# A change to a kernel

A Trainium2 kernel in Tile. Each change is traced through the code before it is run; then its result is given, and at the end why.

## The kernel

This version passes the check below. Parts that the changes do not touch are left out, as marked.

~~~python
from contextlib import ExitStack
import concourse.bass as bass
import concourse.tile as tile
from concourse import mybir
from concourse.bass import ds
from concourse.masks import make_identity
from concourse._compat import with_exitstack
F32 = mybir.dt.float32
I32 = mybir.dt.int32
AF = mybir.ActivationFunctionType
ALU = mybir.AluOpType
AX = mybir.AxisListType
PSUM = bass.MemoryType.PSUM
DRAM = bass.MemoryType.DRAM
P = 128
D = 128
GT = 8
GE = GT * P
W = 128
WG = 512
GL = 4
# ... lines 22 to 28 stand in the diff
    batches = []
    n0 = 0
    while n0 < n_nodes:
        nt = min(NB, (n_nodes - n0) // P)
        rows = P if nt else n_nodes - n0
        nt = max(nt, 1)
        batches.append((n0, rows, nt))
        n0 += rows * nt
    return batches
def last_groups(n_nodes, n_edges):
    ng = -(-n_edges // GE)
    ends = [n0 + rows * nt for n0, rows, nt in batches_of(n_nodes)]
    return [min(ng - 1, -(-(end * n_edges // n_nodes + SLACK) // GE)) for end in ends]
def starts_needed(n_nodes, n_edges):
    ng = -(-n_edges // GE)
    need = [0] * ng
    for (n0, rows, nt), e in zip(batches_of(n_nodes), last_groups(n_nodes, n_edges)):
        for g in range(e + 1, ng):
            need[g] = n0 + rows * nt
    return need
@with_exitstack
def kernel_body(
    ctx: ExitStack,
    tc: tile.TileContext,
    n_edges: int,
    x: bass.AP,
    src_t: bass.AP,
    dst_t: bass.AP,
    ef_t: bass.AP,
    need: bass.AP,
    w_rel_t: bass.AP,
    w_root_t: bass.AP,
    b_rel: bass.AP,
    we1: bass.AP,
    be1: bass.AP,
    we2: bass.AP,
    be2: bass.AP,
    wn1: bass.AP,
    bn1: bass.AP,
    wn2: bass.AP,
    bn2: bass.AP,
    out: bass.AP,
):
    nc = tc.nc
    N = x.shape[0]
    EF = ef_t.shape[0]
    NT = src_t.shape[1]
    NG = NT // GT
    NW = -(-N // WG)
    assert NG <= 512 and N + W <= NW * WG
    batches = batches_of(N)
    ready = last_groups(N, n_edges)
    NBT = len(batches)
    def rows_of(ap, n0, rows, nt):
        return ap[n0 : n0 + rows * nt, :].rearrange("(t p) d -> p t d", p=rows)
    def all_rows(t, rows, nt):
        return t.unsqueeze(1).to_broadcast([P, NB, D])[:rows, :nt, :]
    const = ctx.enter_context(tc.tile_pool(name="const", bufs=1))
    dram = ctx.enter_context(tc.tile_pool(name="dram", bufs=1, space=DRAM))
    def single(shape, name, dtype=F32):
        return const.tile(shape, dtype, name=name)
    h0_d = dram.tile([N, D], F32, name="h0_d")
    h1_d = dram.tile([N, D], F32, name="h1_d")
    agg = single([P, NW * WG], "agg")
    keep = single([P, -(-N // P), D], "keep")
    src_sb = single([P, NT], "src_sb", I32)
    rel = single([P, NG, GT], "rel")
    base_i = single([1, NG], "base_i", I32)
    bad_i = single([1, 1], "bad_i", I32)
    w_root_sb, w_rel_sb = single([D, D], "w_root_sb"), single([D, D], "w_rel_sb")
    we1_sb, we2_sb = single([EF, D], "we1_sb"), single([D, D], "we2_sb")
    wn1_sb, wn2_sb = single([D, D], "wn1_sb"), single([D, D], "wn2_sb")
    be1_sb, bn1_sb = single([D, 1], "be1_sb"), single([D, 1], "bn1_sb")
    be2_sb = single([P, D], "be2_sb")
    b_rel_r, bn2_r = single([1, NB, D], "b_rel_r"), single([1, NB, D], "bn2_r")
    ident, iota = single([P, P], "ident"), single([P, WG], "iota")
    eps, ones_c, ones_r = single([P, 1], "eps"), single([P, 1], "ones_c"), single([1, P], "ones_r")
    with (
        tc.tile_pool(name="fast", bufs=1) as fp,
        tc.tile_pool(name="fast_ps", bufs=1, space=PSUM) as pp,
# ... lines 109 to 142 stand in the diff
            if sem not in sems:
                sems[sem], counts[sem] = tc.alloc_semaphore(f"s_{sem}"), 0
            ins.then_inc(sems[sem], by)
            counts[sem] += by
            return sem, counts[sem]
        def at(engine, *needs):
            best = {}
            for need_ in needs:
                if need_ is not None:
                    best[need_[0]] = max(best.get(need_[0], 0), need_[1])
            for sem, n in best.items():
# ... lines 154 to 201 stand in the diff
            at(V, inc(ins, "dve"))
            for t in range(n):
                ins = V.bn_aggr(mv_[:rows, t, :], st_[:rows, t, :])
            at(A, inc(ins, "dve"))
            ins = A.activation(sd_[:rows, :n], mv_[:rows, :n, 1], AF.Sqrt, bias=eps[:rows])
            return inc(ins, "act")
        def scales(n, rows, mv_, sd_, rs_, nm_, deviations):
            at(V, deviations)
            ins = V.reciprocal(rs_[:rows, :n], sd_[:rows, :n])
            at(V, inc(ins, "dve"))
            ins = V.scalar_tensor_tensor(
                nm_[:rows, :n], mv_[:rows, :n, 0], -1.0, rs_[:rows, :n], op0=ALU.mult, op1=ALU.mult
            )
            return inc(ins, "dve")
        def normalized(h, xr, n, rows, rs_, nm_):
            for t in range(n):
                ins = A.activation(
                    h[:rows, t, :], xr[:rows, t, :], AF.Relu,
# ... lines 220 to 342 stand in the diff
        def node_keep(b):
            n0, rows, nt = batches[b]
            t0 = n0 // P
            at(V, done["h1", b])
            ins = V.tensor_add(keep[:rows, t0 : t0 + nt, :], op[:rows, :nt, :], h1[b % 2][:rows, :nt, :])
            done["keep", b] = inc(ins, "dve")
        def node_hidden(b):
# ... lines 350 to 358 stand in the diff
            t0 = n0 // P
            at(T, done["hid2", b])
            T.matmul(op[:rows, :nt, :], ones_r[:, :rows], bn2_r[:, :nt, :], start=True, stop=False)
            for t in range(nt):
                ins = T.matmul(
                    op[:rows, t, :], hid2[0][:, t * rows : (t + 1) * rows], wn2_sb,
# ... lines 365 to 376 stand in the diff
            ins = S.dma_start(out=dst_i, in_=dst_t.rearrange("p (g t) -> p g t", t=GT))
            done["dst"] = inc(ins, "dst", 16)
            if first < NT:
                ins = S.dma_start(out=src_sb[:, first:], in_=src_t[:, first:])
            done["src", 1] = inc(ins, "src1", 16) if first < NT else done["src", 0]
            done["need"] = inc(S.dma_start(out=need_f, in_=need), "need", 16)
            for t, ap_ in (
                (w_root_sb, w_root_t), (w_rel_sb, w_rel_t), (we1_sb, we1), (we2_sb, we2),
                (wn1_sb, wn1), (wn2_sb, wn2), (be1_sb, be1), (bn1_sb, bn1),
                (be2_sb, be2.to_broadcast([P, D])),
                (b_rel_r, b_rel.unsqueeze(1).to_broadcast([1, NB, D])),
                (bn2_r, bn2.unsqueeze(1).to_broadcast([1, NB, D])),
            ):
                done["const"] = inc(A.dma_start(out=t, in_=ap_), "const", 16)
            ins = G.iota(
                iota, pattern=[[1, WG]], base=0, channel_multiplier=0,
                allow_small_or_imprecise_dtypes=True,
            )
            done["iota"] = inc(ins, "pool")
            at(G, inc(G.memset(ident, 0.0), "pool"))
            ins = G.affine_select(
                out=ident, in_=ident, compare_op=ALU.not_equal, fill=1.0, base=0,
                pattern=[[-1, P]], channel_multiplier=1,
            )
            done["ident"] = inc(ins, "pool")
            V.memset(eps, EPS)
            V.memset(ones_c, 1.0)
            done["ones"] = inc(V.memset(ones_r, 1.0), "dve")
            at(A, done["ones"])
            at(V, done["iota"])
            V.tensor_copy(io, iota[:, :W])
            at(V, done["dst"])
            V.tensor_copy(base_i, dst_i[0:1, :, 0])
            ins = V.tensor_copy(base_f, dst_i[0:1, :, 0])
            at(T, inc(ins, "dve"), done["ones"])
            ins = T.matmul(b4[:, :NG], ones_r, base_f, start=True, stop=True)
            base_ps = inc(ins, "pe")
            at(V, base_ps)
            ins = V.tensor_sub(rel, dst_i, b4[:, :NG].unsqueeze(2).to_broadcast([P, NG, GT]))
            done["rel"] = inc(ins, "dve")
            done["agg"] = inc(V.memset(agg, 0.0), "dve")
            def check_a():
                room = keep.rearrange("p t d -> p (t d)")[:, : NT].rearrange("p (g t) -> p g t", t=GT)
                at(V, done["rel"], done["need"])
                ins = V.tensor_scalar(room, rel, 0.0, None, op0=ALU.is_ge)
                at(V, inc(ins, "dve"))
                ins = V.scalar_tensor_tensor(room, rel, float(W), room, op0=ALU.is_lt, op1=ALU.mult)
                at(V, inc(ins, "dve"))
                V.tensor_reduce(inside_n, room, AX.XY, ALU.add)
                ins = V.tensor_tensor(count, base_f, need_f, ALU.is_lt)
                at(V, inc(ins, "dve"))
                ins = V.tensor_reduce(total[:, 1:2], count, AX.X, ALU.add)
                at(T, inc(ins, "dve"))
                ins = T.matmul(b4[0:1, :1], ones_c, inside_n, start=True, stop=True)
                done["inside"] = inc(ins, "pe")
            def check_b():
                at(V, done["inside"])
                ins = V.tensor_scalar(total[:, 0:1], b4[0:1, :1], -1.0, float(n_edges), op0=ALU.mult, op1=ALU.add)
# ... lines 435 to 497 stand in the diff
        tc.tile_pool(name="slow_ps", bufs=1, space=PSUM) as pp,
    ):
        def norm_relu(xt, rows, nt):
            st = sp.tile([P, NB, 6], F32, name="st")
            mv = sp.tile([P, NB, 2], F32, name="mv")
            for t in range(nt):
                nc.vector.bn_stats(st[:rows, t, :], xt[:rows, t, :])
                nc.vector.bn_aggr(mv[:rows, t, :], st[:rows, t, :])
            sd = sp.tile([P, NB], F32, name="sd")
            nc.scalar.activation(sd[:rows, :nt], mv[:rows, :nt, 1], AF.Sqrt, bias=eps[:rows])
            rs = sp.tile([P, NB], F32, name="rs")
            nc.vector.reciprocal(rs[:rows, :nt], sd[:rows, :nt])
            nm = sp.tile([P, NB], F32, name="nm")
            nc.vector.scalar_tensor_tensor(
                nm[:rows, :nt], mv[:rows, :nt, 0], -1.0, rs[:rows, :nt], op0=ALU.mult, op1=ALU.mult
            )
            h = sp.tile([P, NB, D], F32, name="h")
            for t in range(nt):
                nc.scalar.activation(
                    h[:rows, t, :], xt[:rows, t, :], AF.Relu,
                    bias=nm[:rows, t : t + 1], scale=rs[:rows, t : t + 1],
                )
            return h
        def all_edges(h_d, weighted):
            nc.vector.memset(agg, 0.0)
            with tc.For_i(0, NG, 1) as g:
                idx = sp.tile([P, GT], I32, name="idx")
                nc.sync.dma_start(out=idx, in_=src_t[:, ds(g * GT, GT)])
                to_i = sp.tile([P, GT], I32, name="to_i")
                nc.sync.dma_start(out=to_i, in_=dst_t[:, ds(g * GT, GT)])
                to = sp.tile([P, GT], F32, name="to")
                nc.vector.tensor_copy(to, to_i)
                hs = sp.tile([P, GT, D], F32, name="hs")
                for t in range(GT):
                    nc.gpsimd.indirect_dma_start(
                        out=hs[:, t, :], out_offset=None, in_=h_d,
                        in_offset=bass.IndirectOffsetOnAxis(ap=idx[:, t : t + 1], axis=0),
                    )
                if weighted:
                    ef = sp.tile([EF, GE], F32, name="ef")
                    nc.sync.dma_start(out=ef, in_=ef_t[:, ds(g * GE, GE)])
                    for c in range(0, GT, NB):
                        hp = pp.tile([P, NB * P], F32, name="hp")
                        nc.tensor.matmul(
                            hp, we1_sb, ef[:, c * P : (c + NB) * P], start=True, stop=True
                        )
                        hid = sp.tile([P, NB * P], F32, name="hid")
                        nc.scalar.activation(hid, hp, AF.Silu, bias=be1_sb)
                        wp = pp.tile([P, NB, D], F32, name="wp")
                        for t in range(NB):
                            nc.tensor.matmul(
                                wp[:, t, :], hid[:, t * P : (t + 1) * P], we2_sb,
                                start=True, stop=True,
                            )
                        msg = sp.tile([P, NB, D], F32, name="msg")
                        nc.vector.tensor_add(msg, wp, all_rows(be2_sb, P, NB))
                        nc.vector.tensor_mul(hs[:, c : c + NB, :], msg, hs[:, c : c + NB, :])
                for w in range(NW):
                    off = sp.tile([P, GT], F32, name="off")
                    nc.vector.tensor_scalar_add(off, to, float(-w * WG))
                    oh = sp.tile([P, GT, WG], F32, name="oh")
                    nc.vector.tensor_tensor(
                        oh,
                        iota.unsqueeze(1).to_broadcast([P, GT, WG]),
                        off.unsqueeze(2).to_broadcast([P, GT, WG]),
                        ALU.is_equal,
                    )
                    ap = pp.tile([P, WG], F32, name="ap")
                    for t in range(GT):
                        nc.tensor.matmul(
                            ap, hs[:, t, :], oh[:, t, :], start=(t == 0), stop=(t == GT - 1)
                        )
                    part = agg[:, w * WG : (w + 1) * WG]
                    nc.vector.tensor_add(part, part, ap)
        bad = nc.values_load(bad_i[0:1, 0:1], min_val=0, max_val=NT * P + NG)
        with tc.If(bad > 0):
            for n0, rows, nt in batches:
                xt = sp.tile([P, NB, D], F32, name="xt")
                nc.sync.dma_start(out=xt[:rows, :nt, :], in_=rows_of(x, n0, rows, nt))
                h = norm_relu(xt, rows, nt)
                nc.sync.dma_start(out=rows_of(h0_d, n0, rows, nt), in_=h[:rows, :nt, :])
                tp = pp.tile([P, NB, P], F32, name="tp")
                for t in range(nt):
                    nc.tensor.transpose(tp[:, t, :rows], h[:rows, t, :], ident[:rows, :rows])
                hT = sp.tile([P, NB, P], F32, name="hT")
                nc.scalar.copy(hT[:, :nt, :rows], tp[:, :nt, :rows])
                rp = pp.tile([P, NB, D], F32, name="rp")
                nc.tensor.matmul(
                    rp[:rows, :nt, :], ones_r[:, :rows], b_rel_r[:, :nt, :], start=True, stop=False
                )
                for t in range(nt):
                    nc.tensor.matmul(
                        rp[:rows, t, :], hT[:, t, :rows], w_root_sb, start=False, stop=(t == nt - 1)
                    )
                nc.vector.tensor_add(
                    keep[:rows, n0 // P : n0 // P + nt, :], rp[:rows, :nt, :], xt[:rows, :nt, :]
                )
            all_edges(h0_d, False)
            for n0, rows, nt in batches:
                op = pp.tile([P, NB, D], F32, name="op")
                for t in range(nt):
                    s = n0 + t * rows
                    nc.tensor.matmul(
                        op[:rows, t, :], agg[:, s : s + rows], w_rel_sb, start=True, stop=True
                    )
                kt = keep[:rows, n0 // P : n0 // P + nt, :]
                nc.vector.tensor_add(kt, op[:rows, :nt, :], kt)
                h = norm_relu(keep[:, n0 // P : n0 // P + nt, :], rows, nt)
                nc.sync.dma_start(out=rows_of(h1_d, n0, rows, nt), in_=h[:rows, :nt, :])
                nc.vector.tensor_add(kt, kt, h[:rows, :nt, :])
            all_edges(h1_d, True)
            for n0, rows, nt in batches:
                m = rows * nt
                hp = pp.tile([P, NB * P], F32, name="hp")
                nc.tensor.matmul(hp[:, :m], wn1_sb, agg[:, n0 : n0 + m], start=True, stop=True)
                hid = sp.tile([P, NB * P], F32, name="hid")
                nc.scalar.activation(hid[:, :m], hp[:, :m], AF.Silu, bias=bn1_sb)
                op = pp.tile([P, NB, D], F32, name="op")
                nc.tensor.matmul(
                    op[:rows, :nt, :], ones_r[:, :rows], bn2_r[:, :nt, :], start=True, stop=False
                )
                for t in range(nt):
                    nc.tensor.matmul(
                        op[:rows, t, :], hid[:, t * rows : (t + 1) * rows], wn2_sb,
                        start=False, stop=(t == nt - 1),
                    )
                ot = sp.tile([P, NB, D], F32, name="ot")
                nc.vector.tensor_add(
                    ot[:rows, :nt, :], op[:rows, :nt, :], keep[:rows, n0 // P : n0 // P + nt, :]
                )
                nc.sync.dma_start(out=rows_of(out, n0, rows, nt), in_=ot[:rows, :nt, :])
def kernel(**inputs):
# ... lines 630 to 633 left out
    n_edges = a["src"].shape[0]
    pad = -n_edges % GE
    def by_tile(v, fill):
        return np.pad(v, (0, pad), constant_values=fill).reshape(-1, P).T
    arrays = {
        "x": a["x"],
        "src_t": by_tile(a["src"], 0),
        "dst_t": by_tile(a["dst"], -1),
        "ef_t": np.pad(a["edge_attr_50"].T, ((0, 0), (0, pad))),
        "need": np.array([starts_needed(a["x"].shape[0], n_edges)], np.float32),
        "w_rel_t": a["L0_gnn_W_rel"].T,
        "w_root_t": a["L0_gnn_W_root"].T,
# ... lines 646 to 657 left out
    args = [
        nc.dram_tensor(k, v.shape, mybir.dt.from_np(v.dtype), kind="ExternalInput").ap()
        for k, v in arrays.items()
    ]
    args.append(nc.dram_tensor("out_x", a["x"].shape, F32, kind="ExternalOutput").ap())
    with tile.TileContext(nc) as tc:
        kernel_body(tc, n_edges, *args)
    r = run_bass_kernel_spmd(nc, [arrays], core_ids=[0])
    return r.results[0]["out_x"]
~~~

## The check

Each version is built for the chip and then run in the instruction-level simulator with its race detector on. The run must end, and the outputs must be finite and agree with the reference within bounds. A version can fail by a data race, a semaphore race, a deadlock, NaN or inf, wrong values, a read of memory that it has not written, or a refusal by the build. The simulator fills memory that was never written with NaN and refuses most reads of bytes that still belong to an earlier tile. Tile gives a tile its slot at its first write; tiles of one tag take their slots in the order in which the code first writes them, while other ready work may be reordered; a deadlock over slots is found when the kernel is built.

## Change 1, to the kernel above

~~~diff
--- before.py
+++ after.py
@@ -22,7 +22,8 @@
 NB = 4
 HB = 6
 OB = 3
-EB = 2
+EG = 2
+FG = 16
 SLACK = 3 * GE // 2
 EPS = 1e-5
 def batches_of(n_nodes):
@@ -109,34 +110,34 @@
     ):
         def many(n, shape, name, dtype=F32):
             return [fp.tile(shape, dtype, name=f"{name}{i}") for i in range(n)]
-        dst_i, = many(1, [P, NG, GT], "dst_i", I32)
         base_f, need_f, count = (many(1, [1, NG], n)[0] for n in ("base_f", "need_f", "count"))
         inside_n, = many(1, [P, 1], "inside_n")
         total, = many(1, [1, 2], "total")
         hs = many(HB, [P, GT, D], "hs")
         oh = many(OB, [P, GT, W], "oh")
-        ef = many(EB, [EF, GE], "ef")
-        hid = many(2, [P, NB * P], "hid")
+        ef = many(2, [P, EG * GE], "ef")
+        dst_i = ef[1][:, :NT].bitcast(I32).rearrange("p (g t) -> p g t", t=GT)
+        hid = many(2, [P, GT * P], "hid")
         st, mv = many(2, [P, NB, 6], "st"), many(2, [P, NB, 2], "mv")
         sd, rs, nm = many(2, [P, NB], "sd"), many(2, [P, NB], "rs"), many(2, [P, NB], "nm")
-        stn, = many(1, [P, NB, 6], "stn")
-        mvn, = many(1, [P, NB, 2], "mvn")
-        sdn, rsn, nmn = (many(1, [P, NB], n)[0] for n in ("sdn", "rsn", "nmn"))
+        stn, mvn = many(2, [P, NB, 6], "stn"), many(2, [P, NB, 2], "mvn")
+        sdn, rsn, nmn = (many(2, [P, NB], n) for n in ("sdn", "rsn", "nmn"))
         xt = many(3, [P, NB, D], "xt")
-        h0 = many(1, [P, NB, D], "h0")
-        hT = many(3, [P, NB, P], "hT")
-        h1 = many(2, [P, NB, D], "h1")
+        hT = many(1, [P, NB, P], "hT")
+        h0 = many(3, [P, NB, D], "h0")
+        h1 = h0[:2]
         hid2 = many(1, [P, NB * P], "hid2")
-        ot = many(2, [P, NB, D], "ot")
-        io_b, ap0, ap1, b3, b4, b5, b6, b7 = (
-            pp.tile([P, WG], F32, name=f"bank{i}") for i in range(8)
-        )
+        ot = xt
+        assert NT <= EG * GE
+        io_b, ap0, ap1, b3 = (pp.tile([P, WG], F32, name=f"bank{i}") for i in range(4))
+        hp_b, wp_b = (pp.tile([P, 2 * WG], F32, name=f"pair{i}") for i in range(2))
         io, ap = io_b[:, :W], [ap0[:, :W], ap1[:, :W]]
-        wp = [b.rearrange("p (t d) -> p t d", d=D) for b in (b3, b4)]
-        tp = b3.rearrange("p (t d) -> p t d", d=P)
-        op = b5.rearrange("p (t d) -> p t d", d=D)
-        hp = [b6, b7]
-        AB, WB = len(ap), len(wp)
+        op = b3.rearrange("p (t d) -> p t d", d=D)
+        wp = wp_b.rearrange("p (t d) -> p t d", d=D)
+        tp = wp_b[:, :WG].rearrange("p (t d) -> p t d", d=P)
+        rp = wp_b[:, WG:].rearrange("p (t d) -> p t d", d=D)
+        b4 = hp_b[:, :WG]
+        AB = len(ap)
         V, A, T, G, S = nc.vector, nc.scalar, nc.tensor, nc.gpsimd, nc.sync
         sems, counts, seen, done = {}, {}, {}, {}
         def inc(ins, sem, by=1):
@@ -154,48 +155,34 @@
                 if n > seen.get((engine.engine, sem), 0):
                     seen[engine.engine, sem] = n
                     engine.wait_ge(sems[sem], n)
-        halves = []
-        tiles_of, last = {}, {}
-        for g in range(NG):
-            for c in range(2):
-                n = max(0, min(NB, -(-(n_edges - g * GE) // P) - c * NB))
-                tiles_of[g, c] = n
-                if n:
-                    last[g] = c
-                    halves.append((g, c))
-        place = {k: i for i, k in enumerate(halves)}
+        tiles_of = [min(GT, -(-(n_edges - g * GE) // P)) for g in range(NG)]
         def fetch(layer, g):
-            for t in range(GT):
-                c = t // NB
-                if t - c * NB >= tiles_of[g, c]:
-                    continue
-                if t == 0:
-                    k = layer * NG + g
-                    at(G, done["src", 0 if g < 8 else 1], done.get(("ap", k - HB)))
-                    if layer:
-                        at(G, *(done["h1 out", b] for b in range(max(0, NBT - 2), NBT)))
+            k = layer * NG + g
+            at(G, done["src", 0 if g < 8 else 1], done.get(("ap", k - HB)))
+            if layer:
+                at(G, *(done["h1 out", b] for b in range(max(0, NBT - 2), NBT)))
+            elif g >= FG:
+                at(G, *(done["h0 out", b] for b in range(max(0, NBT - 3), NBT)))
+            for t in range(tiles_of[g]):
                 ins = G.indirect_dma_start(
-                    out=hs[(layer * NG + g) % HB][:, t, :], out_offset=None,
-                    in_=h1_d if layer else x,
+                    out=hs[k % HB][:, t, :], out_offset=None,
+                    in_=h1_d if layer else x if g < FG else h0_d,
                     in_offset=bass.IndirectOffsetOnAxis(
                         ap=src_sb[:, g * GT + t : g * GT + t + 1], axis=0
                     ),
                 )
-                done["hs", layer, g, c] = inc(ins, f"hs{(layer * NG + g) % HB}_{c}", 16)
-        def rows_in(layer, g):
-            return hs[(layer * NG + g) % HB]
+                done["hs", k] = inc(ins, f"hs{k % HB}", 16)
         def compare(layer, g):
-            n = tiles_of[g, 0] + tiles_of[g, 1]
+            n = tiles_of[g]
             k = layer * NG + g
             at(V, done.get(("ap", k - OB)), done["rel"])
-            ins = V.tensor_tensor(
+            return V.tensor_tensor(
                 oh[k % OB][:, :n, :],
                 io.unsqueeze(1).to_broadcast([P, n, W]),
                 rel[:, g, :n].unsqueeze(2).to_broadcast([P, n, W]),
                 ALU.is_equal,
             )
-            done["oh", k] = inc(ins, "dve")
-        def stats(layer, xr, n, rows, st_, mv_, sd_, free):
+        def stats(xr, n, rows, st_, mv_, sd_, free):
             at(V, *free)
             for t in range(n):
                 ins = V.bn_stats(st_[:rows, t, :], xr[:rows, t, :])
@@ -220,123 +207,139 @@
                     bias=nm_[:rows, t : t + 1], scale=rs_[:rows, t : t + 1],
                 )
             return inc(ins, "act")
-        def norm_a(i):
-            g, c = halves[i]
-            xr = rows_in(0, g)[:, c * NB : (c + 1) * NB, :]
-            b = i % 2
-            done["sd", i] = stats(
-                0, xr, tiles_of[g, c], P, st[b], mv[b], sd[b],
-                (done["hs", 0, g, c], done.get(("h", i - 2))),
-            )
-        def norm_b(i):
-            g, c = halves[i]
-            xr = rows_in(0, g)[:, c * NB : (c + 1) * NB, :]
-            b, n = i % 2, tiles_of[g, c]
-            at(A, scales(n, P, mv[b], sd[b], rs[b], nm[b], done["sd", i]))
-            done["h", i] = normalized(xr, xr, n, P, rs[b], nm[b])
+        def norm(g):
+            for c in range(0, tiles_of[g], NB):
+                n = min(NB, tiles_of[g] - c)
+                xr = hs[g % HB][:, c : c + NB, :]
+                b = c // NB
+                dev = stats(xr, n, P, st[b], mv[b], sd[b], (done["hs", g], done.get(("h", b))))
+                at(A, scales(n, P, mv[b], sd[b], rs[b], nm[b], dev))
+                done["h", b] = normalized(xr, xr, n, P, rs[b], nm[b])
+            done["h of", g] = done["h", b]
         def load(g):
-            n = (tiles_of[g, 0] + tiles_of[g, 1]) * P
-            if g >= EB:
-                at(S, done["hp", place[g - EB, last[g - EB]]])
-            ins = S.dma_start(out=ef[g % EB][:, :n], in_=ef_t[:, g * GE : g * GE + n])
-            done["ef", g] = inc(ins, f"ef{g % EB}", 16)
-        def hidden(i):
-            g, c = halves[i]
-            n = tiles_of[g, c] * P
-            at(T, done["ef", g], done.get(("hid", i - 2)), done["const"])
-            ins = T.matmul(
-                hp[i % 2][:, :n], we1_sb, ef[g % EB][:, c * NB * P : c * NB * P + n],
-                start=True, stop=True,
-            )
-            done["hp", i] = inc(ins, "pe")
-            at(A, done["hp", i], done.get(("wp", i - 2)))
-            ins = A.activation(hid[i % 2][:, :n], hp[i % 2][:, :n], AF.Silu, bias=be1_sb)
-            done["hid", i] = inc(ins, "act")
-            if c == last[g] and g + EB < NG:
-                load(g + EB)
-        def weigh(i):
-            g, c = halves[i]
-            n = tiles_of[g, c]
-            at(T, done["hid", i], done.get(("msg", i - WB)), done["hT free"])
+            n = min(EG, NG - g)
+            e = ef[g // EG % 2]
+            at(S, done.get(("hp", g - EG - 1)))
+            ins = S.dma_start(out=e[:EF, : n * GE], in_=ef_t[:, g * GE : (g + n) * GE])
+            done["ef", g // EG] = inc(ins, f"ef{g // EG % 2}", 16)
+        def hidden(g):
+            n = tiles_of[g] * P
+            if g % EG == 0:
+                load(g)
+            at(T, done["ef", g // EG], done.get(("hid", g - 1)), done["const"])
+            e = ef[g // EG % 2][:EF, g % EG * GE : (g % EG + 1) * GE]
+            for c in range(0, n, WG):
+                m = min(WG, n - c)
+                ins = T.matmul(hp_b[:, c : c + m], we1_sb, e[:, c : c + m], start=True, stop=True)
+            done["hp", g] = inc(ins, "pe")
+            at(A, done["hp", g], done.get(("wp", g - 2)))
+            ins = A.activation(hid[g % 2][:, :n], hp_b[:, :n], AF.Silu, bias=be1_sb)
+            done["hid", g] = inc(ins, "act")
+        def weigh(g):
+            n = tiles_of[g]
+            at(T, done["hid", g], done.get(("msg", g - 1)), done["keep", NBT - 1])
             for t in range(n):
                 ins = T.matmul(
-                    wp[i % WB][:, t, :], hid[i % 2][:, t * P : (t + 1) * P], we2_sb,
-                    start=True, stop=True,
-                )
-            done["wp", i] = inc(ins, "pe")
-            w = wp[i % WB][:, :n, :]
-            h = rows_in(1, g)[:, c * NB : c * NB + n, :]
-            at(V, done["wp", i])
-            ins = V.tensor_add(w, w, all_rows(be2_sb, P, n))
-            at(V, inc(ins, "dve"), done["hs", 1, g, c])
-            done["msg", i] = inc(V.tensor_mul(h, w, h), "dve")
-        def scatter(layer, i):
-            g, c = halves[i]
+                    wp[:, t, :], hid[g % 2][:, t * P : (t + 1) * P], we2_sb, start=True, stop=True
+                )
+            done["wp", g] = inc(ins, "pe")
+            compare(1, g)
+            at(V, done["wp", g])
+            w, h = wp[:, :n, :], hs[(NG + g) % HB][:, :n, :]
+            ins = V.tensor_add(w, w, be2_sb.unsqueeze(1).to_broadcast([P, n, D]))
+            at(V, inc(ins, "dve"), done["hs", NG + g])
+            done["msg", g] = inc(V.tensor_mul(h, w, h), "dve")
+        def scatter(layer, g):
             k = layer * NG + g
-            at(T, done["msg", i] if layer else done["h", i], done["oh", k], done.get(("add", k - AB)))
-            for t in range(tiles_of[g, c]):
+            if layer:
+                at(T, done["msg", g])
+            else:
+                at(T, done["h of", g] if g < FG else done["hs", k], done["oh", k])
+            at(T, done.get(("add", k - AB)))
+            for t in range(tiles_of[g]):
                 ins = T.matmul(
-                    ap[k % AB], rows_in(layer, g)[:, c * NB + t, :], oh[k % OB][:, c * NB + t, :],
-                    start=(c == 0 and t == 0), stop=(c == last[g] and t == tiles_of[g, c] - 1),
-                )
-            if c == last[g]:
-                done["ap", k] = inc(ins, "pe")
+                    ap[k % AB], hs[k % HB][:, t, :], oh[k % OB][:, t, :],
+                    start=(t == 0), stop=(t == tiles_of[g] - 1),
+                )
+            done["ap", k] = inc(ins, "pe")
         firsts = {}
         def add(layer, g):
             k = layer * NG + g
             if g % GL == 0:
-                _, firsts[k // 1] = nc.values_load_multi_w_load_instructions(
+                _, firsts[k] = nc.values_load_multi_w_load_instructions(
                     base_i[0:1, g : min(g + GL, NG)],
                     engines=[mybir.EngineType.DVE], min_val=0, max_val=N - 1,
                 )
             at(V, done["ap", k], done.get(("add", k - 1)), done["agg"])
             window = agg[:, ds(firsts[k - g % GL][g % GL], W)]
             done["add", k] = inc(V.tensor_add(window, window, ap[k % AB]), "dve")
+            return done["add", k]
         def node_load(b):
             n0, rows, nt = batches[b]
-            at(S, done.get(("x1", b - 3)))
+            at(S, done.get(("kept", b - 3)))
             ins = S.dma_start(out=xt[b % 3][:rows, :nt, :], in_=rows_of(x, n0, rows, nt))
             done["xt", b] = inc(ins, f"xt{b % 3}", 16)
         def node_root(b):
             n0, rows, nt = batches[b]
-            xr = xt[b % 3]
-            dev = stats(0, xr, nt, rows, stn, mvn, sdn, (done["xt", b], done.get("nodes act")))
-            at(A, scales(nt, rows, mvn, sdn, rsn, nmn, dev), done.get(("tp", b - 1)))
-            at(T, normalized(h0[0], xr, nt, rows, rsn, nmn), done.get(("hT", b - 1)), done["ident"])
+            t0 = n0 // P
+            xr, h = xt[b % 3], h0[b % 3]
+            dev = stats(xr, nt, rows, stn[0], mvn[0], sdn[0], (done["xt", b], done.get("h0")))
+            at(A, scales(nt, rows, mvn[0], sdn[0], rsn[0], nmn[0], dev))
+            at(A, done.get(("h0 out", b - 3)), done.get(("tp", b - 3)))
+            done["h0"] = normalized(h, xr, nt, rows, rsn[0], nmn[0])
+            at(S, done["h0"])
+            ins = S.dma_start(out=rows_of(h0_d, n0, rows, nt), in_=h[:rows, :nt, :])
+            done["h0 out", b] = inc(ins, f"h0out{b % 3}", 16)
+            at(T, done["h0"], done.get(("hT", b - 1)), done["ident"])
             for t in range(nt):
-                ins = T.transpose(tp[:, t, :rows], h0[0][:rows, t, :], ident[:rows, :rows])
+                ins = T.transpose(tp[:, t, :rows], h[:rows, t, :], ident[:rows, :rows])
             done["tp", b] = inc(ins, "pe")
-            at(A, done["tp", b], done.get(("op", b - 3)))
-            done["hT", b] = inc(A.copy(hT[b % 3][:, :nt, :rows], tp[:, :nt, :rows]), "act")
-            done["nodes act"] = done["hT", b]
+        def node_root_b(b):
+            n0, rows, nt = batches[b]
+            t0 = n0 // P
+            at(A, done["tp", b], done.get(("rp", b - 1)))
+            done["hT", b] = inc(A.copy(hT[0][:, :nt, :rows], tp[:, :nt, :rows]), "act")
+            at(T, done["hT", b], done.get(("kept", b - 1)), done["const"], done["ones"], done["checked"])
+            T.matmul(
+                rp[:rows, :nt, :], ones_r[:, :rows], b_rel_r[:, :nt, :], start=True, stop=False
+            )
+            for t in range(nt):
+                ins = T.matmul(
+                    rp[:rows, t, :], hT[0][:, t, :rows], w_root_sb, start=False, stop=(t == nt - 1)
+                )
+            done["rp", b] = inc(ins, "pe")
+        def node_root_c(b):
+            n0, rows, nt = batches[b]
+            t0 = n0 // P
+            at(V, done["rp", b])
+            ins = V.tensor_add(
+                keep[:rows, t0 : t0 + nt, :], rp[:rows, :nt, :], xt[b % 3][:rows, :nt, :]
+            )
+            done["kept", b] = inc(ins, "dve")
         def node_sum(b):
             n0, rows, nt = batches[b]
-            at(T, done["hT", b], done["add", ready[b]], done.get(("keep", b - 1)), done["const"], done["ones"])
-            T.matmul(
-                op[:rows, :nt, :], ones_r[:, :rows], b_rel_r[:, :nt, :], start=True, stop=False
-            )
+            t0 = n0 // P
+            at(T, done["add", ready[b]], done.get(("keep", b - 1)), done["const"])
             for t in range(nt):
                 s = n0 + t * rows
-                T.matmul(op[:rows, t, :], agg[:, s : s + rows], w_rel_sb, start=False, stop=False)
-                ins = T.matmul(
-                    op[:rows, t, :], hT[b % 3][:, t, :rows], w_root_sb, start=False, stop=(t == nt - 1)
-                )
+                ins = T.matmul(op[:rows, t, :], agg[:, s : s + rows], w_rel_sb, start=True, stop=True)
             done["op", b] = inc(ins, "pe")
-            at(V, done["op", b])
+            at(V, done["op", b], done["kept", b])
             o = op[:rows, :nt, :]
-            ins = V.tensor_add(o, o, xt[b % 3][:rows, :nt, :])
-            done["x1", b] = inc(ins, "dve")
+            ins = V.tensor_add(o, o, keep[:rows, t0 : t0 + nt, :])
             done["dev", b] = stats(
-                0, op, nt, rows, stn, mvn, sdn, (done["x1", b], done.get("nodes act"))
+                op, nt, rows, stn[1], mvn[1], sdn[1], (inc(ins, "dve"), done.get(("h1", b - 1)))
             )
             ins = V.memset(agg[:, n0 : n0 + rows * nt], 0.0)
             done["agg"] = inc(ins, "dve")
         def node_norm(b):
             n0, rows, nt = batches[b]
-            at(A, scales(nt, rows, mvn, sdn, rsn, nmn, done["dev", b]), done.get(("h1 out", b - 2)),
-               done.get(("keep", b - 2)))
-            done["h1", b] = normalized(h1[b % 2], op, nt, rows, rsn, nmn)
-            done["nodes act"] = done["h1", b]
+            at(A, scales(nt, rows, mvn[1], sdn[1], rsn[1], nmn[1], done["dev", b]))
+            if b < 2:
+                at(A, *(done["h0 out", b] for b in range(max(0, NBT - 3), NBT)))
+            else:
+                at(A, done["h1 out", b - 2], done["keep", b - 2])
+            done["h1", b] = normalized(h1[b % 2], op, nt, rows, rsn[1], nmn[1])
             at(S, done["h1", b])
             ins = S.dma_start(out=rows_of(h1_d, n0, rows, nt), in_=h1[b % 2][:rows, :nt, :])
             done["h1 out", b] = inc(ins, f"h1out{b % 2}", 16)
@@ -350,9 +353,9 @@
             n0, rows, nt = batches[b]
             m = rows * nt
             at(T, done["add", NG + ready[b]], done.get(("ot", b - 1)), done["keep", NBT - 1])
-            ins = T.matmul(b5[:, :m], wn1_sb, agg[:, n0 : n0 + m], start=True, stop=True)
+            ins = T.matmul(b3[:, :m], wn1_sb, agg[:, n0 : n0 + m], start=True, stop=True)
             at(A, inc(ins, "pe"), done.get(("out mm", b - 1)))
-            ins = A.activation(hid2[0][:, :m], b5[:, :m], AF.Silu, bias=bn1_sb)
+            ins = A.activation(hid2[0][:, :m], b3[:, :m], AF.Silu, bias=bn1_sb)
             done["hid2", b] = inc(ins, "act")
         def node_out(b):
             n0, rows, nt = batches[b]
@@ -365,12 +368,12 @@
                     start=False, stop=(t == nt - 1),
                 )
             done["out mm", b] = inc(ins, "pe")
-            at(V, done["out mm", b], done.get(("out", b - 2)))
-            o = ot[b % 2][:rows, :nt, :]
+            at(V, done["out mm", b], done.get(("out", b - 3)))
+            o = ot[b % 3][:rows, :nt, :]
             ins = V.tensor_add(o, op[:rows, :nt, :], keep[:rows, t0 : t0 + nt, :])
             done["ot", b] = inc(ins, "dve")
             at(S, done["ot", b])
-            done["out", b] = inc(S.dma_start(out=rows_of(out, n0, rows, nt), in_=o), f"out{b % 2}", 16)
+            done["out", b] = inc(S.dma_start(out=rows_of(out, n0, rows, nt), in_=o), f"out{b % 3}", 16)
         with tc.tile_critical():
             first = min(8, NG) * GT
             done["src", 0] = inc(S.dma_start(out=src_sb[:, :first], in_=src_t[:, :first]), "src0", 16)
@@ -435,63 +438,59 @@
                 at(V, inc(ins, "dve"))
                 ins = V.tensor_add(total[:, 0:1], total[:, 0:1], total[:, 1:2])
                 at(V, inc(ins, "dve"))
-                done["hT free"] = inc(V.tensor_copy(bad_i, total[:, 0:1]), "dve")
+                done["checked"] = inc(V.tensor_copy(bad_i, total[:, 0:1]), "dve")
             beside = {0: {}, 1: {}}
-            def plan(layer, i, what):
-                beside[layer].setdefault(min(max(i, 0), len(halves)), []).append(what)
-            plan(0, 4, check_a)
-            plan(0, 6, check_b)
-            before = len(halves)
-            roots = []
-            for b in reversed(range(NBT)):
-                before = min(2 * ready[b] - 4, before - 4)
-                roots.append((b, before))
-            for b, i in reversed(roots):
-                plan(0, i - 6, lambda b=b: node_load(b))
-                plan(0, i, lambda b=b: node_root(b))
+            def plan(layer, g, what):
+                beside[layer].setdefault(min(max(g, 0), NG), []).append(what)
+            plan(0, 0, check_a)
+            plan(0, 0, check_b)
             for b in range(NBT):
-                i = place.get((ready[b] + 1, 0), len(halves)) + 1
-                plan(0, i, lambda b=b: node_sum(b))
-                plan(0, i + 1, lambda b=b: node_norm(b))
-                plan(0, i + 2, lambda b=b: node_keep(b))
-                plan(1, i, lambda b=b: node_hidden(b))
-                plan(1, i + 1, lambda b=b: node_out(b))
+                plan(0, b // 2, lambda b=b: node_root(b))
+                plan(0, b // 2, lambda b=b: node_load(b + 3) if b + 3 < NBT else None)
+                plan(0, b // 2, lambda b=b: node_root_b(b))
+                plan(0, b // 2, lambda b=b: node_root_c(b))
+            for b in range(NBT):
+                for layer, parts in ((0, (node_sum, node_norm, node_keep)), (1, (node_hidden, node_out))):
+                    for j, part in enumerate(parts):
+                        plan(layer, ready[b] + 2 + j, lambda b=b, part=part: part(b))
+            for b in range(min(3, NBT)):
+                node_load(b)
             for layer in range(2):
-                k = layer * NG
-                for g in range(min(HB, NG)):
-                    fetch(layer, g)
-                for g in range(min(OB - 1, NG)):
-                    compare(layer, g)
-                if layer:
-                    for i in range(min(3, len(halves))):
-                        hidden(i)
-                        if i < 2:
-                            weigh(i)
-                for i, (g, c) in enumerate(halves):
+                fetch(layer, 0)
+                if not layer:
+                    done["oh", 0] = inc(compare(0, 0), "dve")
+                else:
+                    for g in range(min(2, NG)):
+                        hidden(g)
+                    weigh(0)
+                for g in range(NG):
+                    k = layer * NG + g
+                    if g + 1 < NG:
+                        fetch(layer, g + 1)
                     if not layer:
-                        norm_a(i)
-                    if c == 0 and g + OB - 1 < NG:
-                        compare(layer, g + OB - 1)
-                    if c == (0 if not layer else last[g]) and g:
-                        add(layer, g - 1)
-                    if not layer:
-                        norm_b(i)
-                    elif i + 3 < len(halves):
-                        hidden(i + 3)
-                    scatter(layer, i)
-                    if layer and i + 2 < len(halves):
-                        weigh(i + 2)
-                    if c == last[g] and g + HB < NG:
-                        fetch(layer, g + HB)
-                    for what in beside[layer].get(i, ()):
+                        if g + 1 < NG:
+                            ins = compare(0, g + 1)
+                        if g:
+                            done["oh", k + 1] = add(0, g - 1)
+                        elif g + 1 < NG:
+                            done["oh", k + 1] = inc(ins, "dve")
+                        if g < FG:
+                            norm(g)
+                        scatter(0, g)
+                    else:
+                        if g:
+                            add(1, g - 1)
+                        if g + 2 < NG:
+                            hidden(g + 2)
+                        scatter(1, g)
+                        if g + 1 < NG:
+                            weigh(g + 1)
+                    for what in beside[layer].get(g, ()):
                         what()
-                    if not layer and i == len(halves) - 8:
-                        for g_ in range(min(EB, NG)):
-                            load(g_)
                 add(layer, NG - 1)
-                for what in beside[layer].get(len(halves), ()):
+                for what in beside[layer].get(NG, ()):
                     what()
-            for b in range(max(0, NBT - 2), NBT):
+            for b in range(max(0, NBT - 3), NBT):
                 at(S, done["out", b])
     with (
         tc.tile_pool(name="slow", bufs=1) as sp,
~~~

### Trace

1. Hunks in order.
- Constants: `EB` goes; `EG = 2` and `FG = 16` come.
- Buffers: `ef` becomes two [P, 2048] tiles and `dst_i` a view of `ef[1]`. `hid` doubles. `h0` has three tiles, `h1 = h0[:2]`, `hT` one, `ot = xt`. The node statistics get two sets.
- PSUM: four single banks and two pairs. `b4` lies in `hp_b`; `tp` and `rp` are the halves of `wp_b`; `op` is `b3`.
- Edge helpers: whole groups replace halves; one semaphore `hs{k%6}` per slot; groups from 16 on gather from `h0_d`; `compare` no longer increments.
- Node helpers: `node_root` is split in three, stores h0 on `h0out{b%3}`, and puts root + bias + x into `keep`. `node_load` waits on "kept".
- Output: `b3`, `ot[b % 3]`, `out{b%3}`.
- Schedule: `beside` is indexed by group; the loops are rewritten.

2. Space. In KiB per partition: `ef` 8 to 16, `hid` 4 to 8, `h0` 2 to 6, `hT` 6 to 2, `h1` 4 to 0, `ot` 4 to 0. That is +4, less the old `dst_i` of NT*4 bytes. Growth is at most about 4 KiB; no sum is made here. PSUM is 4 + 2*2 = 8 banks, exactly the number the Trainium skill's PSUM page gives. `hidden` cuts matmuls at `WG` = 512 columns, one bank each; 128-column slices of `wp` never cross a bank.

3. Could `load(2)` overwrite `dst_i` in `ef[1]` too early? Its `done.get(("hp", -1))` gives no wait. SyncE has, however, already executed `at(S, done["h1", b])` in layer 0. That activation waited on a DVE count later than the `rel` subtraction, the last reader of `dst_i`. Closed by that chain. `load(4)` waits for hp 1, the last read of `ef[0]` by groups 0 and 1.

4. Compare without its own increment. Layer 0, trip 0: `done["oh", 1] = inc(ins, "dve")`. Trip 1: compare(0,2), then `done["oh", 2] = add(0, 0)`, a later DVE instruction whose increment covers the compare on the strict FIFO queue. In layer 1, `compare(1, g)` precedes the multiply behind `done["msg", g]`, on which the scatter waits. Slot reuse: compare k waits for ap k-3. No cycle appears: scatter k waits for add k-2, issued before it.

5. Gathers. Eight DMAs add 128 to `hs{k%6}`, and the last recorded count requires all of them. Slot reuse waits for ap k-6. For g >= 16, `h0 out` of the last three batches covers the three semaphores, and batch b's write waits for b-3. Both this lookup and the one in `node_norm` need all roots issued beforehand; N is not printed, so this rests on shapes that cannot be seen.

6. Single `hp_b` and `wp_b`. `hidden(g)` waits for hid g-1, the ScalarE read of both banks. `weigh(g)` waits for msg g-1, the last DVE read. `weigh(0)` waits for keep NBT-1, after every use of `tp` and `rp`. The `b4` reader ends at "checked", on which TensorE waits in `node_root_b`. Closed. One `op` bank requires keep b-1 to be issued before sum b; sum, norm and keep now span two groups, so `ready` must advance by two per batch, away from the clamp. That ratio is not printed either.

7. Node roots, batch 0. At g = 0 the list holds check_a, check_b, then by the planning loop:
```
plan(0, b // 2, lambda b=b: node_root(b))
plan(0, b // 2, lambda b=b: node_load(b + 3) if b + 3 < NBT else None)
plan(0, b // 2, lambda b=b: node_root_b(b))
plan(0, b // 2, lambda b=b: node_root_c(b))
```
`setdefault(...).append` keeps that order, and `what()` runs it in that order. So `node_load(3)` is traced after `node_root(0)` and before `node_root_c(0)`.
In it stands `at(S, done.get(("kept", b - 3)))`, which looks up ("kept", 0). The only writer of that key is `done["kept", b] = inc(ins, "dve")` in `node_root_c`, which has not run. The lookup gives None, and `at` skips it through `if need_ is not None`. SyncE gets no wait.

8. Does something else hold SyncE back? `xt[3 % 3]` is `xt[0]`. Its readers for batch 0 are bn_stats, the normalizing activations, and the DVE add `keep[...] = rp + xt[b % 3]` in `node_root_c`. SyncE's latest wait is `at(S, done["h0"])` in `node_root(0)`, before the h0 store. It orders the first two readers only. The add comes later: it waits for rp 0, which needs the transposes, the `hT` copy and the matmuls. Nothing between the h0 wait and the load waits for DVE's add or for TensorE.
In the other direction, DVE waits on `done["xt", 3]` only in `node_root(3)`, after the add. So the DMA write of `xt[0]` and the DVE read are unordered both ways.

9. Later trips. At b = 1, `node_load(4)` looks up ("kept", 1), again unset, and rewrites `xt[1]` before `node_root_c(1)`. Its h0 wait does not cover the add of batch 1 either. A middle b repeats this for `xt[b % 3]`. Only the last three batches issue no load. The fault needs NBT >= 4, that is, more than 1536 nodes. The three-deep rotation, the `b + 3 < NBT` load and the `FG = 16` cut suggest a graph larger than that, though N is not shown.

10. Remaining aliases. `hT[0]` waits for rp b-1, and `rp` for kept b-1, which is set by then. `h1[0]` and `h1[1]` are written after the last h0 stores; ScalarE has also waited for every tp in `node_root_b`, so TensorE's reads of `h0` are over. `ot = xt` is first written in layer 1, after all DVE reads of `xt`, and reuse waits for out b-3. The final waits cover three output semaphores. All close.

11. Weighing. The operand and bank changes are legal as far as printed. The `ready` spacing and the root lookups are only possible faults. The missing wait of step 7 exists on every schedule once there are four batches: the DMA for batch b+3 writes `xt[b % 3]` while the DVE add of batch b still has to read it. Wrong residual values could follow, but the race detector meets the unordered pair first. The forecast is a data race on `xt`.

Verdict before the run: it fails with a data race (chance of passing: 5 in 100).

### Result

The version failed with a data race.

~~~text
RaceCondition: Single-core race (core 0)
READ(xt0_128) without proper synchronization with prior op WRITE(xt0_128) that updates s_xt0 to 32, but this READ only waited on s_xt0 >= 16. The prior op is SDMA packets on HWDGE queue of SP (qSPDynamicHW) engines 0,1,2,3,4,5,6,7,8,9,10,11,12,13,14,15 (#8 on engine 0).
Prior Instruction I-331 :  SP DMACopy out=[dt.float32@xt0_128_set:[[512, 128], [128, 4], [1, 128]]] in=[dt.float32@in_x_set+196608:[[128, 128], [16384, 4], [1, 128]]] queue=qSPDynamicHW mode=Copy oob_is_err=True cce_op=AluOpType.bypass single_packet=False ant_dge_precooked=True  update:S[s_xt0]+=16
Current Instruction I-343 : DVE TensorTensor wait:S[s_pe]>=5 out=[dt.float32@keep_63_set:[[12544, 128], [1, 512]]] in=[dt.float32@pair1_141_set+512:[[1024, 128], [1, 512]], dt.float32@xt0_128_set:[[512, 128], [1, 512]]] op=AluOpType.add  update:S[s_dve]++1
~~~

## Trying a fix

Step 7 found it. I-331 is `node_load(3)` (196608 = 1536*128) raising `s_xt0` to 32; I-343 is batch 0's add in `node_root_c`, for which only 16 was awaited. The load must be planned after `node_root_c`, where `("kept", b)` exists.

~~~diff
--- before.py
+++ after.py
@@ -447,7 +447,7 @@
             for b in range(NBT):
                 plan(0, b // 2, lambda b=b: node_root(b))
-                plan(0, b // 2, lambda b=b: node_load(b + 3) if b + 3 < NBT else None)
                 plan(0, b // 2, lambda b=b: node_root_b(b))
                 plan(0, b // 2, lambda b=b: node_root_c(b))
+                plan(0, b // 2, lambda b=b: node_load(b + 3) if b + 3 < NBT else None)
             for b in range(NBT):
                 for layer, parts in ((0, (node_sum, node_norm, node_keep)), (1, (node_hidden, node_out))):
~~~

SyncE now waits for kept b, the add that reads `xt[b % 3]` last, before rewriting that tile. That add follows DVE's wait for the old load, so the next increment of 16 is ordered too. No buffer or count changes. The wait names work already traced, so it closes no cycle. The build got through the root lookups. A later race that the first one hid remains the risk, but the other aliases recount as ordered, so a pass is likely. Chance of passing: 85 in 100.

The patched version passed the check.

The run confirms the order of tracing as the fault; the patched version was not run on a chip. The patch cures the race and adds no more order than `xt[b % 3]` needs. It gives up the overlap of the reload with the `hT` copy, the root matmuls and the `keep` add, and keeps the rest of the change. Calling `node_load(b + 3)` at the end of `node_root_c`, still only if `b + 3 < NBT`, would give the same order.

## Why change 1 failed

The deciding rule comes from the code: `done.get(...)` gives a wait only if its key was recorded earlier in tracing order. Before the change the guard was a like lookup of `"x1"`; `roots` placed the loads apart from the sums, likely late enough for that key to exist.

The Trainium skill's DMA page puts semaphore waits on the issuing sequencer before dispatch, so a chip would be exposed too (not run).

The trace in hindsight. The forecast before the run was right. Steps 7 and 8 decided it.

Step 9 is false in "more than 1536 nodes". `batches_of` gives leftover tiles and leftover rows separate batches, so 1153 nodes already make four: 512, 512, 128 and 1.

The message settles the doubt about size. A `keep` row of 12544 is 98 tiles of 128, hence 25 or 26 batches. All roots are then planned by group 12, before the fetch of group 16 traced in trip 15, which closes step 5's doubt for the gathers. For `node_norm` the group depends on `ready`, whose values are not printed; its lookup is `done["h0 out", b]` in brackets, so a missing key would have stopped the tracing, and both versions were traced and run. Step 6 left the spacing of `ready` open; the patched version passed with it unchanged.

To carry over. When a hand-synchronised kernel's waits come from `done.get(...)`, check in tracing order that each reuse guard's key is recorded before the lookup, or that another wait already orders the reuse, as in step 3. Look above all where a reload is planned between the stages of a split helper and the last stage still reads the buffer.
